# A change to a kernel

A Trainium2 kernel in raw Bass. Each change is traced through the code before it is run; then its result is given, and at the end why.

## The kernel

This version passes the check below. Parts that the changes do not touch are left out, as marked.

~~~python
import concourse.bass as bass
from concourse import mybir
from contextlib import ExitStack, contextmanager
import numpy as np
F32=mybir.dt.float32; F16=mybir.dt.float16; U32=mybir.dt.uint32
ALU=mybir.AluOpType; ACT=mybir.ActivationFunctionType; AX=mybir.AxisListType
NB, NT, KC = 8, 256, 4
DT=0.01; S=1024.0; SW=64.0; US=1.0/(S*SW)
@contextmanager
def cleared(nc, sems):
    yield
    nc.clear_and_free_semaphores(sems)
    nc.all_engine_barrier()
def phase_semaphores(nc, stack):
    own=[]
    stack.enter_context(cleared(nc,own))
    def sem(name):
        own.append(nc.alloc_semaphore(name=name))
        return own[-1]
# ... lines 20 to 26 left out
def looped(e, first, end): return e.bass.Fori(first,end,engines=bass.OrderedEngineSet([e.engine]),hint_back_edge=True)
IND=bass.IndirectOffsetOnAxis
class NS: pass
def consts(nc, K):
    sb=K.sb
    K.ident=sb('ident',[128,128]); K.tri=sb('tri',[128,128]); K.ones=sb('ones',[128,128]); K.iota8=sb('iota8',[128,8])
    s=K.sem('s_consts')
    with nc.Block() as b:
        @b.gpsimd
        def _(e):
            G=nc.gpsimd
            G.memset(K.ident[:],0.0).then_inc(s,1)
            G.memset(K.tri[:],1.0).then_inc(s,1)
            G.memset(K.ones[:],1.0).then_inc(s,1)
            G.iota(K.iota8[:],pattern=[[1,8]],base=0,channel_multiplier=0,allow_small_or_imprecise_dtypes=True).then_inc(s,1)
# ... lines 42 to 48 stand in the diff
        NP=4
        x=side.rearrange('p (i n) -> p i n',n=512); wqk=sb('a_wqk',[128,2,2,64]); wv=sb('a_wv',[128,2,16]); wor=sb('a_wor',[128,16,256]); wos=sb('a_wos',[128,256]); pc=sb('a_pc',[128,4])
        cm=sb('a_cm',[128,4,512]); CB=sb('a_CB',[128,512]); warm=sb('a_warm',[128,8])
        QA=sb('a_QA',[128,2,512]); KA=sb('a_KA',[128,2,512]); QM=sb('a_QM',[128,512]); V4=sb('a_V4',[128,2,4,2,64]); NM=sb('a_NM',[128,4,128])
# ... lines 53 to 69 stand in the diff
                else: e.wait_ge(s_z,3)
                e.dma_start(RS[0:32,n%2],CS[32:64,n%2]).then_inc(s_rs[n%2],16)
                e.dma_start(RS[64:96,n%2],CS[96:128,n%2]).then_inc(s_rs[n%2],16)
        def evicted(e,n):
            if n>0:
                for hh in range(2): e.wait_ge(s_oc[hh],n)
        @b_.tensor
        def _(e):
            def proj(n):
                e.wait_ge(s_xp[n],16)
                if n>=1: e.wait_ge(s_qk,2*n); e.wait_ge(s_mx,8*n)
                evicted(e,4*(n-2))
                for t in range(2):
                    dst=(psP,psX[0])[t]
                    for d in range(2):
# ... lines 85 to 97 stand in the diff
                    o=hh*64; u=n*8+qc*2+hh
                    if u>=2: e.wait_ge(s_mx,u-1)
                    T.matmul(psX[hh][:,:],QA[o:o+34,n%2,qc*128:(qc+1)*128],KA[o:o+34,n%2,:],start=True,stop=True).then_inc(s_X,1)
            def turn_max(n):
                e.wait_ge(s_mx,n*8+8)
                if n>=1: e.wait_ge(s_qm,n)
                for qc in range(4):
                    i=T.transpose(psN[:,qc*128:(qc+1)*128],NM[:,qc,:],K.ident[:])
                i.then_inc(s_nt,1)
            def scores(n,kc):
                if kc==0: e.wait_ge(s_qm,n+1); evicted(e,4*(n-1))
                for hh in range(2):
                    o=hh*64; u=n*8+kc*2+hh
                    if u>=2: e.wait_ge(s_e,u-1)
                    T.matmul(psE[hh][:,:],KA[o:o+34,n%2,kc*128:(kc+1)*128],QM[o:o+34,:],start=True,stop=True).then_inc(s_L,1)
# ... lines 113 to 120 left out
            def outputs(n):
                e.wait_ge(s_ct,n+1); e.wait_ge(s_e,8*min(n+2,NP)); e.wait_ge(s_mx,8*min(n+3,NP))
                for step in range(4):
                    bank=(psE,psX)[step%2]
                    for hh in range(2):
                        o=hh*64
                        if step>=2: e.wait_ge(s_oc[hh],4*n+step-1)
                        if step<2:
                            for i in range(2):
                                sc=step*2+i
                                j=T.matmul(bank[hh][:,i*256:(i+1)*256],CT[o:o+16,n%2,sc*128:(sc+1)*128],wos[o:o+16,:],start=True,stop=True)
                        else: j=T.matmul(bank[hh][:,:],wos[o:o+16,(step-2)*128:(step-1)*128],CT[o:o+16,n%2,:],start=True,stop=True)
# ... lines 133 to 142 stand in the diff
                if more: scan(n+1,0)
                scores(n,1)
                if more: scan(n+1,1)
                context(n,0)
                scores(n,2)
                if more: scan(n+1,2)
                context(n,1)
# ... lines 150 to 156 stand in the diff
        def copy_out(e,op,n,hh,step):
            e.wait_ge(s_o[hh],4*n+step+1)
            b=2*n+hh; src=((psE,psX)[step%2])[hh]
            if step<2: op(C0T[:,2*step:2*step+2,b*256:(b+1)*256],src[:,:].rearrange('p (h t) -> p h t',h=2)).then_inc(s_oc[hh],1)
            else: op(C0N[:,b*2+step-2,:],src[:,:]).then_inc(s_oc[hh],1)
        @b_.scalar
        def _(e):
            A.activation(warm[:],K.iota8[:],ACT.Exp)
            def evac_v(n):
                e.wait_ge(s_vt,n+1)
                if n>=2: e.wait_ge(s_c,(n-2)*4+4)
                else: e.wait_ge(s_z,3)
                A.activation(V4[:,n%2,:,:,0:16],psV[:,0:128].rearrange('p (k h v) -> p k h v',k=4,h=2),ACT.Copy).then_inc(s_v4,1)
            def exps(n,kc):
                for hh in range(2):
                    e.wait_ge(s_L,n*8+kc*2+hh+1)
                    if n>=1: e.wait_ge(s_c,(n-1)*4+kc+1)
                    A.activation(PT[:,kc,hh,:],psE[hh][:,:],ACT.Exp).then_inc(s_e,1)
            def evac_c(n):
                e.wait_ge(s_c,n*4+4)
                if n>=2: e.wait_ge(s_ct,n-1); e.wait_ge(s_rs[n%2],n//2*32)
                A.activation(CS[:,n%2,:],psC[:,:],ACT.Copy).then_inc(s_cs,1)
            act=lambda o,i: A.activation(o,i,ACT.Copy)
            evac_v(0)
            for n in range(NP):
                more=n+1<NP
                if n>=1: evac_c(n-1)
                exps(n,0)
                if more: evac_v(n+1)
                for kc in range(1,4): exps(n,kc)
                if n>=1:
                    for step in range(4): copy_out(e,act,n-1,0,step)
            evac_c(NP-1)
            for step in range(4): copy_out(e,act,NP-1,0,step)
        @b_.gpsimd
# ... lines 192 to 197 stand in the diff
                    for hh in range(2): e.wait_ge(s_o[hh],4*(n-1))
                G.tensor_tensor(CT[:,n%2,:],CS[:,n%2,:],RV[:],ALU.mult).then_inc(s_ct,1)
        @b_.vector
        def _(e):
            V.memset(NM[:],0.0).then_inc(s_z,1)
            e.wait_ge(s_w,48); e.wait_ge(s_z,3); e.wait_ge(s_cm,32)
            def rows_q(n):
                e.wait_ge(s_p,2*n+1)
                V.tensor_scalar(QA[:,n%2,:],psP[:,:],pc[:,3:4],pc[:,2:3],ALU.add,ALU.mult).then_inc(s_qk,1)
            def rows_k(n):
                if n>=1: e.wait_ge(s_qk,n*2)
                V.tensor_scalar(CB[:],cm[:,n,:],pc[:,0:1],pc[:,1:2],ALU.mult,ALU.add).then_inc(s_m,1)
                e.wait_ge(s_m,n+1); e.wait_ge(s_p,2*n+2)
                if n>=2: e.wait_ge(s_L,(n-2)*8+8)
                V.scalar_tensor_tensor(KA[:,n%2,:],psX[0][:,:],pc[:,3:4],CB[:],ALU.add,ALU.mult).then_inc(s_qk,1)
            def maximum(n,qc):
                for hh in range(2):
                    e.wait_ge(s_X,n*8+qc*2+hh+1)
                    if n>=1 and qc==0: e.wait_ge(s_nt,n)
                    V.tensor_reduce(NM[:,qc,hh*64+32:hh*64+33],psX[hh][:,:],AX.X,ALU.max,negate=True).then_inc(s_mx,1)
            def rows_m(n):
                e.wait_ge(s_nt,n+1); e.wait_ge(s_qk,n*2+2)
                if n>=1: e.wait_ge(s_L,n*8)
                V.tensor_tensor(QM[:],psN[:,:],QA[:,n%2,:],ALU.add).then_inc(s_qm,1)
            def recip(n):
# ... lines 223 to 226 left out
                V.tensor_tensor(RV[:],RS[:,n%2,:],cm[:,n,:],ALU.mult).then_inc(s_rv,1)
            cp=lambda o,i: V.tensor_copy(o,i)
            rows_q(0); rows_k(0)
            for qc in range(4): maximum(0,qc)
            for n in range(NP):
# ... lines 232 to 246 stand in the diff
            for step in range(4): copy_out(e,cp,NP-1,1,step)
H=704
def bc(ap,shape): return ap.to_broadcast(shape)
def route(nc, ch, e, K, L, r, s_d, s_exp):
    V=nc.vector; n=L.shape[1]
    up=lambda a: bc(a[:].unsqueeze(2),[128,n,8])
    io=bc(K.iota8[:].unsqueeze(1),[128,n,8])
    ch.step(V.tensor_reduce(r.mx[:],L,AX.X,ALU.max))
    ch.step(V.tensor_tensor(r.d[:],L,up(r.mx),ALU.subtract))
    r.n_d=ch.n
    V.tensor_scalar(r.m[:],r.d[:],0.0,-8.0,ALU.is_ge,ALU.mult).then_inc(s_d,1)
    e.wait_ge(s_d,1)
    ch.step(V.tensor_tensor(r.m[:],r.m[:],io,ALU.add))
    ch.step(V.tensor_reduce(r.idx[:],r.m[:],AX.X,ALU.min))
    ch.step(V.tensor_scalar(r.idx[:],r.idx[:],8.0,None,ALU.add))
    ch.step(V.tensor_tensor(r.oh[:],io,up(r.idx),ALU.is_equal))
    e.wait_ge(s_exp,1)
    ch.step(V.tensor_reduce(r.gate[:],r.ex[:],AX.X,ALU.add))
    ch.step(V.reciprocal(r.gate[:],r.gate[:]))
def route_bufs(sb,t,n):
    r=NS(); r.mx=sb(t+'_mx',[128,n]); r.d=sb(t+'_d',[128,n,8]); r.m=sb(t+'_m',[128,n,8]); r.idx=sb(t+'_idx',[128,n]); r.oh=sb(t+'_oh',[128,n,8]); r.ex=sb(t+'_ex',[128,n,8]); r.gate=sb(t+'_gate',[128,n])
    return r
def moe0(nc, K, XT, s_res, C0T, C0N, side, wm, s_gw, wih_d, wg_d, w13_d, w2a_d, w2b_d, sw13_d, sw2a_d, sw2b_d, xd, oe):
    CAP=256
    with ExitStack() as c:
        sb=lambda n,s,d=F32: c.enter_context(nc.sbuf_tensor(n,s,d)); sem=K.sem
        wg=sb('m_wg',[128,4,8]); w13=[wm[:,0:8*H].rearrange('p (d n) -> p d n',d=4),side[:,0:8*H].rearrange('p (d n) -> p d n',d=4)]; w2=[sb(f'm_w2{i}',[128,6,512]) for i in range(2)]
        lg=sb('m_lg',[8,2048]); r=route_bufs(sb,'m',16)
        pos=sb('m_pos',[128,16,8]); ps1=sb('m_place',[128,16]); keep=sb('m_keep',[128,16]); gk=sb('m_gk',[128,16]); fl=sb('m_fl',[128,16]); sc=sb('m_sc',[128,16],U32); ga=sb('m_ga',[128,16],U32)
        zero=wm[:,8*H:8*H+512]; xr=sb('m_xr',[128,2,512]); XdT=side[:,5632:6656].rearrange('p (d n) -> p d n',d=4); sA=side[:,6656:7680].rearrange('p (s n) -> p s n',s=2); hT=sb('m_hT',[128,6,512]); ob=[side[:,7680:8192],sb('m_ob1',[128,512])[:]]
        ps=[c.enter_context(nc.psum_tensor(f'm_ps{i}',[128,512],F32)) for i in range(8)]
        s_w=sem('m_w'); s_wt=[sem(f'm_wt{i}') for i in range(2)]; s_l=sem('m_l'); s_lc=sem('m_lc'); s_lt=sem('m_lt'); s_ch=sem('m_ch'); s_d=sem('m_d'); s_exp=sem('m_exp')
# ... lines 279 to 281 left out
        V=nc.vector; A=nc.scalar; T=nc.tensor
# ... lines 283 to 286 left out
        def _(e):
# ... lines 288 to 309 left out
        def _(e):
            e.wait_ge(s_zf,16)
            e.wait_ge(s_idx,2)
            for i in range(16):
                e.indirect_dma_start(xd,IND(sc[:,i:i+1],0),C0N[:,i,:],None,bounds_check=2047,oob_is_err=False).then_inc(s_sc,16)
            e.wait_ge(s_sc,256)
            with looped(e,0,8) as ex:
                e.wait_ge(s_xt, ex)
                e.dma_start(xr[:],xd.rearrange('(r s p) n -> r p s n',p=128,s=2)[ex]).then_inc(s_xr,16)
            e.wait_ge(s_oe,256)
            for i in range(16):
                e.indirect_dma_start(C0N[:,i,:],None,oe,IND(ga[:,i:i+1],0),bounds_check=2047,oob_is_err=False).then_inc(s_g[i],16)
        @b_.tensor
        def _(e):
# ... lines 324 to 343 left out
            def shared(k):
                up(lambda d:C0T[:,d,bass.ds(k*512,512)],1,k*6,512)
                e.wait_ge(s_h, k*6+6)
                for dc in range(4):
                    dst=ps[4+dc%2]
# ... lines 349 to 393 left out
        def _(e):
# ... lines 395 to 429 left out
        def _(e):
# ... lines 431 to 462 left out
            for g in range(16):
                e.wait_ge(s_gt,g+1)
                dst=XT[:,:,g*128:(g+1)*128]
                V.tensor_tensor(dst,dst,ps[g%4][:,:].rearrange('p (d n) -> p d n',d=4),ALU.add).then_inc(s_gc,1)
def gates(nc, K, XT, GRZ, HQ, wih, s_gw, whi, wlo, chi, clo, bhn, whh_d, bih_d, bhh_d, wT_d):
    with ExitStack() as c:
        sb=lambda n,s,d=F32: c.enter_context(nc.sbuf_tensor(n,s,d)); sem=phase_semaphores(nc,c)
        V=nc.vector; A=nc.scalar; T=nc.tensor
        wc=sb('g_wc',[128,4,512]); bgi=sb('g_bgi',[128,12]); bhh=sb('g_bhh',[128,12])
        ps=[c.enter_context(nc.psum_tensor(f'w_ps{i}',[128,512],F32)) for i in range(8)]
        s_w=sem('w_in'); s_wc=sem('w_chunk'); s_gi=sem('w_gi'); s_gc=sem('w_gc'); s_sp=sem('w_split'); s_b=sem('w_bias')
# ... lines 474 to 476 left out
        def _(e):
            e.dma_start(bgi[:],bih_d).then_inc(s_w,16)
            e.dma_start(bhh[:],bhh_d).then_inc(s_w,16)
            for i in range(4):
                if i>0: e.wait_ge(s_sp,i*3)
                e.dma_start(wc[:],whh_d[:,:,i*512:(i+1)*512] if i<3 else wT_d).then_inc(s_wc,16)
        @b_.tensor
        def _(e):
            e.wait_ge(s_gw,16)
            with looped(e,0,4) as k:
                for m in range(12):
                    bank=m%4
                    if m<4: e.wait_ge(s_gc, k*12)
                    else: e.wait_ge(s_gc, k*12+m-3)
                    for d in range(4):
                        i=T.matmul(ps[bank][:,:],wih[:,d,m*128:(m+1)*128],XT[:,d,bass.ds(k*512,512)],start=d==0,stop=d==3)
                    i.then_inc(s_gi,1)
        @b_.scalar
        def _(e):
            e.wait_ge(s_b,2)
            with looped(e,0,4) as k:
                for m in range(12):
                    dst=GRZ[:,m,bass.ds(k*2,2),:] if m<8 else HQ[:,m-8,bass.ds(k*2,2),:]
                    e.wait_ge(s_gi, k*12+m+1)
                    A.activation(dst.rearrange('p b t -> p (b t)'),ps[m%4][:,:],ACT.Identity,bias=bgi[:,m:m+1]).then_inc(s_gc,1)
        @b_.vector
        def _(e):
            e.wait_ge(s_w,32)
            V.tensor_tensor(bgi[:,0:8],bgi[:,0:8],bhh[:,0:8],ALU.add).then_inc(s_b,1)
            V.tensor_copy(m4(bhn[:]),bc(bhh[:,8:12].unsqueeze(2),[128,4,8])).then_inc(s_b,1)
            for i in range(4):
                hi=whi[:,:,i*512:(i+1)*512] if i<3 else chi[:]
                lo=wlo[:,:,i*512:(i+1)*512] if i<3 else clo[:]
                e.wait_ge(s_wc,i*16+16)
                V.tensor_scalar(hi,wc[:],SW,None,ALU.mult).then_inc(s_sp,1)
                e.wait_ge(s_sp,i*3+1)
                V.scalar_tensor_tensor(wc[:],wc[:],SW,hi,ALU.mult,ALU.subtract).then_inc(s_sp,1)
                e.wait_ge(s_sp,i*3+2)
                V.tensor_scalar(lo,wc[:],S,None,ALU.mult).then_inc(s_sp,1)
# ... lines 516 to 518 left out
def scan(nc, K, XT, GRZ, HQ, wm, whi, wlo, chi, clo, bhn, cond_d, bias_d, wb_d, bb_d, ar_d, bw_d, wup, wdn, wup_d, wdn_d, s_pw):
    with ExitStack() as c:
        sb=lambda n,s,d=F32: c.enter_context(nc.sbuf_tensor(n,s,d)); sem=phase_semaphores(nc,c)
        V=nc.vector; G=nc.gpsimd; A=nc.scalar; T=nc.tensor
        c0=sb('s_c0',[128,32]); warm=sb('s_warm',[128,32])
# ... lines 524 to 546 left out
        hh=h*EPS/6
# ... lines 548 to 551 left out
        def _(e):
            e.dma_start(c0[:],cond_d).then_inc(s_c,16)
            e.dma_start(bi[:],bias_d).then_inc(s_c,16)
            for t,dr in ((ar,ar_d),(wb,wb_d),(bw,bw_d),(bb[:],bb_d)): e.dma_start(t,dr).then_inc(s_lw,16)
            e.wait_ge(g_h,NT)
            e.dma_start(wup,wup_d).then_inc(s_pw,16)
            e.dma_start(wdn,wdn_d).then_inc(s_pw,16)
        @b.tensor
        def _(e):
# ... lines 561 to 577 left out
            def experts(s):
# ... lines 579 to 589 left out
                if 2<=i<10:
                    for u in (2*(i-2),2*(i-2)+1):
                        dc,d=u//4,u%4
# ... lines 593 to 611 left out
        def _(e):
# ... lines 613 to 653 left out
        def _(e):
# ... lines 655 to 670 left out
        def _(e):
# ... lines 672 to 720 left out
            def experts(s,part):
# ... lines 722 to 728 left out
                    at['mk']=ch.did(V.scalar_tensor_tensor(mk[:],psh[:,128:136],mx[:,0:1],io[:],ALU.is_ge,ALU.mult))
# ... lines 730 to 735 left out
                elif i in (12,13):
                    dc=2*(i-12)+part
# ... lines 738 to 843 left out
def retrieve_experts(nc, K, XT, HQ, wm, mem, s_pw, rows_d, bup_d, bdn_d, wqr_d, keys_d, de_d, ue_d):
    with ExitStack() as c:
        sb=lambda n,s,d=F32: c.enter_context(nc.sbuf_tensor(n,s,d)); sem=phase_semaphores(nc,c)
        V=nc.vector; A=nc.scalar; T=nc.tensor; G=nc.gpsimd
# ... lines 848 to 864 left out
        bank=lambda n: c.enter_context(nc.psum_tensor(n,[128,512],F32))
        psu=[bank('p_up0'),bank('p_up1')]; psd=bank('p_dn'); pss=[[bank(f'p_sim{i}{j}') for j in range(2)] for i in range(2)]; psq=bank('p_pq')
        psz=[psu[0],psu[1],psd]; pst=pss[0]; psw=[psu,pss[1]]; pso=[psd,psq]
        s_w=sem('p_w'); s_kw=sem('p_keys'); s_kb=sem('p_kbd'); s_io=sem('p_iota'); s_m=sem('p_mm'); s_mc=sem('p_mc')
# ... lines 869 to 873 left out
        def _(e):
# ... lines 875 to 904 left out
        def _(e):
            G.iota(ior[:],pattern=[[1,128]],base=0,channel_multiplier=0,allow_small_or_imprecise_dtypes=True).then_inc(s_io,1)
            G.iota(iop[:],pattern=[[1,1]],base=0,channel_multiplier=1,allow_small_or_imprecise_dtypes=True).then_inc(s_io,1)
        @b_.tensor
        def _(e):
# ... lines 910 to 1007 left out
        def _(e):
            def hidden(s,m):
                n=s*8+m//2
                if m%2==0: e.wait_ge(s_u,n+1)
                if m==0 and s>=1: e.wait_ge(s_h,s)
                A.activation(U[:,m,:],psu[n%2][:,(m%2)*256:(m%2+1)*256],ACT.Silu,bias=bup[:,m:m+1]).then_inc(s_uc,1)
# ... lines 1014 to 1063 left out
        def _(e):
# ... lines 1065 to 1130 left out
            def product(n):
                i,q=n//4,n%4
                e.wait_ge(s_t,n+1)
                if q==0: ch.after(at['A1'])
                V.tensor_tensor(A1[:,q*16:(q+1)*16,:],pst[n%2][:,:].rearrange('p (j c) -> p j c',c=32),A1[:,q*16:(q+1)*16,:],ALU.mult).then_inc(s_pr,1)
# ... lines 1136 to 1153 left out
            def result(i):
                e.wait_ge(s_o,i+1)
                x=XT[:,:,i*128:(i+1)*128]
                V.tensor_tensor(x,x,pso[i%2][:,:].rearrange('p (d n) -> p d n',d=4),ALU.add).then_inc(s_x,1)
# ... lines 1158 to 1177 left out
            weights_hot(1)
            pairs_hot(7)
            for i in range(NTL):
                for q in range(3): pairs_hot(4*i+8+q)
# ... lines 1182 to 1209 stand in the diff
                    e.dma_start(RC[hh*32:hh*32+32,n%2,:],CS[hh*64+32:hh*64+33,n%2,:].rearrange('p (a b) -> p a b',a=32)).then_inc(s_rs[n%2],16)
                e.wait_ge(s_rc,n+1)
                e.dma_start(rd[n%2],RC[:,n%2,:]).then_inc(s_rd[n%2],16)
                e.wait_ge(s_rd[n%2],n//2*16+16)
# ... lines 1214 to 1230 stand in the diff
                e.wait_ge(s_xn,b+1)
                if n>=1: e.wait_ge(s_qs,n)
                for d in range(2):
                    i=T.matmul(psP[:,:],wq[:,n%4,d,:],xn[:,d,:],start=d==0,stop=d==1)
                i.then_inc(s_p,1)
            def scan(n,qc):
                if qc==0: e.wait_ge(s_qk,n*2+2)
                for hh in range(2):
                    o=hh*64; u=n*8+qc*2+hh
                    if u>=2: e.wait_ge(s_mx,u-1)
                    T.matmul(psX[hh][:,:],QA[o:o+34,n%2,qc*128:(qc+1)*128],KA[o:o+34,n%2,:],start=True,stop=True).then_inc(s_X,1)
            def turn_max(n):
                e.wait_ge(s_mx,n*8+8)
                if n>=1: e.wait_ge(s_qm,n)
                e.wait_ge(s_xn,(n+1)//4+1 if n<NP-1 else 8)
# ... lines 1246 to 1249 left out
            def turn_v(n):
# ... lines 1251 to 1256 left out
                i.then_inc(s_vt,1)
            def scores(n,kc):
                if kc==0: e.wait_ge(s_qm,n+1)
                for hh in range(2):
                    o=hh*64; u=n*8+kc*2+hh
                    if u>=2: e.wait_ge(s_e,u-1)
                    T.matmul(psE[hh][:,:],KA[o:o+34,n%2,kc*128:(kc+1)*128],QM[o:o+34,:],start=True,stop=True).then_inc(s_L,1)
            def context(n,kc):
                e.wait_ge(s_e,n*8+kc*2+2)
                if kc==0:
                    e.wait_ge(s_v4,n+1)
                    if n>=1: e.wait_ge(s_cs,n)
                for hh in range(2):
                    i=T.matmul(psC[hh*64:hh*64+64,:],V4[:,n%2,kc,hh*64:hh*64+64],PT[:,kc,hh,:],start=kc==0,stop=kc==3)
# ... lines 1271 to 1283 stand in the diff
                more=n+1<NP
                if more: proj(n+1)
                turn_max(n)
                if n>=1: context(n-1,3)
                scores(n,0)
                if more: scan(n+1,0)
                scores(n,1)
                if more: scan(n+1,1)
                context(n,0)
                scores(n,2)
                if more: scan(n+1,2); turn_v(n+1)
                context(n,1)
                scores(n,3)
                if n%4==2 and n//4+1<8: turn_x(n//4+1)
                if more: scan(n+1,3)
                context(n,2)
                if n%4==0 and n>=4: outproj(n//4-1)
            context(NP-1,3)
            outproj(7)
# ... lines 1303 to 1309 stand in the diff
                A.activation(xn[:,0,:],psN[:,:],ACT.Copy)
                A.activation(xn[:,1,:],psV[:,:],ACT.Copy).then_inc(s_xn,1)
            def evac_q(n):
                e.wait_ge(s_qk,n*2+2)
                if n>=1: e.wait_ge(s_vt,n)
                A.activation(qs[:],psP[:,:],ACT.Identity,bias=pc[:,3:4]).then_inc(s_qs,1)
            def evac_v(n):
                e.wait_ge(s_vt,n+1)
                if n>=2: e.wait_ge(s_c,(n-2)*4+4)
                A.activation(V4[:,n%2].rearrange('p a n -> p (a n)'),psV[:,:],ACT.Copy).then_inc(s_v4,1)
            def exps(n,kc):
                for hh in range(2):
                    e.wait_ge(s_L,n*8+kc*2+hh+1)
                    if n>=1: e.wait_ge(s_c,(n-1)*4+kc+1)
                    A.activation(PT[:,kc,hh,:],psE[hh][:,:],ACT.Exp).then_inc(s_e,1)
# ... lines 1325 to 1334 left out
            for n in range(NP):
                more=n+1<NP
# ... lines 1337 to 1345 left out
            evac_c(NP-1)
            evac_o(7)
        @b_.gpsimd
        def _(e):
            G.memset(RS[:],1.0).then_inc(s_z,1)
            for n in range(NP):
                e.wait_ge(s_rb[n%2],n//2*32+32)
                if n%4==0 and n>=4: e.wait_ge(s_o,n//4*2)
                G.tensor_tensor(CT[:,n%4,:],CS[:,n%2,:],RS[:,n%2,:],ALU.mult).then_inc(s_ct,1)
# ... lines 1355 to 1362 stand in the diff
                e.wait_ge(s_p,n+1); e.wait_ge(s_m,n//4*2+2)
                V.scalar_tensor_tensor(QA[:,n%2,:],psP[:,:],pc[:,3:4],RB[:],ALU.add,ALU.mult).then_inc(s_qk,1)
            def rows_k(n):
                if n>=2: e.wait_ge(s_L,(n-2)*8+8)
                V.scalar_tensor_tensor(KA[:,n%2,:],psP[:,:],pc[:,3:4],CB[:],ALU.add,ALU.mult).then_inc(s_qk,1)
            def maximum(n,qc):
                for hh in range(2):
                    e.wait_ge(s_X,n*8+qc*2+hh+1)
                    if n>=1 and qc==0: e.wait_ge(s_nt,n)
                    V.tensor_reduce(NM[:,qc,hh*64+32:hh*64+33],psX[hh][:,:],AX.X,ALU.max,negate=True).then_inc(s_mx,1)
            def rows_m(n):
                e.wait_ge(s_nt,n+1); e.wait_ge(s_qk,n*2+2)
                if n>=1: e.wait_ge(s_L,n*8)
                V.tensor_tensor(QM[:],psN[:,:],QA[:,n%2,:],ALU.add).then_inc(s_qm,1)
# ... lines 1377 to 1380 left out
            for qc in range(4): maximum(0,qc)
            for n in range(NP):
                more=n+1<NP
                if more:
# ... lines 1385 to 1387 left out
                if more:
                    rows_k(n+1)
                    for qc in range(4):
                        maximum(n+1,qc)
# ... lines 1392 to 1477 stand in the diff
    with ExitStack() as c:
        K=NS()
        K.sb=lambda n,s,d=F32: c.enter_context(nc.sbuf_tensor(n,s,d))
        K.sem=lambda n: c.enter_context(nc.semaphore(n))
        consts(nc,K)
        XT=K.sb('XT',[128,4,2048]); s_x=K.sem('s_x')
        xd=nc.dram_tensor('expert_rows',[2048,512],F32,kind='Internal').ap()
# ... lines 1485 to 1494 stand in the diff
            with ExitStack() as c2:
# ... lines 1496 to 1502 stand in the diff
                s_pw=c2.enter_context(nc.semaphore('p_weights'))
                with ExitStack() as c3:
                    sb=lambda n,s,d=F32: c3.enter_context(nc.sbuf_tensor(n,s,d))
                    whi=sb('g_whi',[128,4,1536],F16); wlo=sb('g_wlo',[128,4,1536],F16); chi=sb('k_whi',[128,4,512],F16); clo=sb('k_wlo',[128,4,512],F16); bhn=sb('g_bhn',[128,32])
                    gates(nc,K,XT,GRZ,HQ,wm[:].rearrange('p (d n) -> p d n',d=4),s_gw,whi,wlo,chi,clo,bhn,whh,bih,bhh,couplingT)
# ... lines 1508 to 1520 stand in the diff
    w={k:np.asarray(a) for k,a in w.items()}
    x=np.asarray(x); cond=np.asarray(cond_2048)
    rows=lambda a: a.reshape(-1,128,a.shape[-1]).transpose(1,0,2)
    vec=lambda a: a.reshape(-1,128).T
    wqk0=np.zeros((256,2,64),np.float32); pc0=np.zeros((128,4),np.float32)
    for i,n in enumerate('qk'): wqk0[:,i,0:16]=w[f'L0_cond_W{n}'][1]
    for o in (0,64):
        pc0[o:o+16]=[1,0,0.25,0]; pc0[o+32]=[0,1,0,1]; pc0[o+33]=[1e30,-1e30,1,1]
    wq3=np.zeros((256,4,2,64),np.float32)
    wq3[:,:,:,0:32]=w['L3_cond_Wq'].T.reshape(256,4,2,32)
    pc=np.zeros((128,4),np.float32)
    wo3=np.zeros((128,4,256),np.float32); wo3_=w['L3_cond_Wo'].T.reshape(4,2,32,256)
# ... lines 1533 to 1537 left out
    ins=dict(
        x_nat=x.reshape(8,2,128,512).transpose(2,0,1,3).reshape(128,16,512),
        xT=x.transpose(2,0,1).reshape(4,128,2048).transpose(1,0,2),
        cond=cond, cond32=cond.T.reshape(4,128,8).transpose(1,0,2).reshape(128,32),
        wqk0=rows(wqk0.reshape(256,128)).reshape(128,2,2,64), wv0=rows(w['L0_cond_Wv'][1]), pc0=pc0, wo0=w['L0_cond_Wo'].reshape(16,16,256).transpose(1,0,2),
# ... lines 1543 to 1552 left out
        wq=rows(w['L2_ffn_W_q']),
        keys=w['L2_ffn_keys'].transpose(2,0,3,1).reshape(2,4,2,64,64).transpose(2,3,0,1,4).reshape(128,8,64),
        deT=rows(w['L2_ffn_down_embed'].T), ue=rows(w['L2_ffn_up_embed']),
        wq3=wq3.reshape(2,128,4,128).transpose(1,2,0,3), wo3=wo3, pc=pc,
        ar3=rows(np.concatenate([w['L3_ffn_A'].reshape(512,512),w['L3_ffn_Wr']],0).T), br3=w['L3_ffn_br'].reshape(8,1),
        bw3=rows(w['L3_ffn_B'].transpose(0,2,1).reshape(512,512)))
# ... lines 1559 to 1569 left out
~~~

## The check

Each version is built for the chip and then run in the instruction-level simulator with its race detector on. The run must end, and the outputs must be finite and agree with the reference within bounds. A version can fail by a data race, a semaphore race, a deadlock, NaN or inf, wrong values, a read of memory that it has not written, or a refusal by the build. The simulator fills memory that was never written with NaN and refuses most reads of bytes that still belong to an earlier tile.

## Change 1, to the kernel above

~~~diff
--- before.py
+++ after.py
@@ -42,7 +42,7 @@
             e.wait_ge(s,4)
             G.affine_select(out=K.ident[:],in_=K.ident[:],compare_op=ALU.not_equal,fill=1.0,base=0,pattern=[[-1,128]],channel_multiplier=1)
             G.affine_select(out=K.tri[:],in_=K.tri[:],compare_op=ALU.is_ge,fill=0.0,base=0,pattern=[[1,128]],channel_multiplier=-1)
-def attn0(nc, K, C0T, C0N, side, x_nat, wqk_d, wv_d, wo_d, cond_row, pc_d):
+def attn0(nc, K, XT, s_res, C0T, C0N, side, xT_d, x_nat, wqk_d, wv_d, wo_d, cond_row, pc_d):
     with ExitStack() as c:
         sb=lambda n,s,d=F32: c.enter_context(nc.sbuf_tensor(n,s,d)); sem=phase_semaphores(nc,c)
         V=nc.vector; A=nc.scalar; T=nc.tensor; G=nc.gpsimd
@@ -53,17 +53,18 @@
         PT=sb('a_PT',[128,4,2,512]); CS=sb('a_CS',[128,2,512]); RS=sb('a_RS',[128,2,512]); RV=sb('a_RV',[128,512]); CT=sb('a_CT',[128,2,512])
         ps=[c.enter_context(nc.psum_tensor(f'a_ps{i}',[128,512],F32)) for i in range(8)]
         psE=ps[0:2]; psX=ps[2:4]; psP,psC,psN,psV=ps[4:8]
-        s_w=sem('a_w'); s_cm=sem('a_cm'); s_xp=[sem(f'a_x{i}') for i in range(NP)]; s_p=sem('a_p'); s_qk=sem('a_qk'); s_vt=sem('a_vt'); s_v4=sem('a_v4'); s_z=sem('a_z'); s_wos=sem('a_wos'); s_m=sem('a_m')
+        s_w=sem('a_w'); s_cm=sem('a_cm'); s_xp=[sem(f'a_x{i}') for i in range(NP)]; s_p=sem('a_p'); s_qk=sem('a_qk'); s_vt=sem('a_vt'); s_v4=sem('a_v4'); s_z=sem('a_z'); s_wos=sem('a_wos'); s_wr=sem('a_wsum'); s_m=sem('a_m')
         s_X=sem('a_X'); s_mx=sem('a_mx'); s_nt=sem('a_nt'); s_qm=sem('a_qm'); s_L=sem('a_L'); s_e=sem('a_e'); s_c=sem('a_c'); s_cs=sem('a_cs'); s_rs=[sem(f'a_rs{i}') for i in range(2)]; s_rc=sem('a_rc'); s_rv=sem('a_rv'); s_ct=sem('a_ct')
         s_o=[sem(f'a_o{i}') for i in range(2)]; s_oc=[sem(f'a_oc{i}') for i in range(2)]
         b_=c.enter_context(nc.Block())
         @b_.sync
         def _(e):
+            e.dma_start(x[:,0:4],x_nat[:,0:4]).then_inc(s_xp[0],16)
             for t,d in ((wqk[:],wqk_d),(wv[:],wv_d),(pc[:],pc_d)): e.dma_start(t,d).then_inc(s_w,16)
-            e.dma_start(x[:,0:4],x_nat[:,0:4]).then_inc(s_xp[0],16)
             for hh in range(2): e.dma_start(cm[hh*64:hh*64+64],cond_row.rearrange('(n h) s -> h n s',h=2)[hh].partition_broadcast(64)).then_inc(s_cm,16)
             for n in range(1,NP): e.dma_start(x[:,4*n:4*n+4],x_nat[:,4*n:4*n+4]).then_inc(s_xp[n],16)
             for o in (0,64): e.dma_start(wor[o:o+16],wo_d).then_inc(s_wos,16)
+            e.dma_start(XT[:],xT_d).then_inc(s_res,16)
             for n in range(NP):
                 e.wait_ge(s_cs,n+1)
                 if n>=2: e.wait_ge(s_rv,n-1)
@@ -85,13 +86,13 @@
                         for hh in range(2):
                             i=T.matmul(dst[hh*64:hh*64+64,:],wqk[:,d,t,:],x[:,(2*n+hh)*2+d,:],start=d==0,stop=d==1)
                     i.then_inc(s_p,1)
-                if n>=1: e.wait_ge(s_v4,n)
-                for kc in range(4):
-                    for hh in range(2):
-                        for d in range(2):
-                            u=kc*2+hh
-                            i=T.matmul(psV[:,u*16:u*16+16],x[:,(2*n+hh)*2+d,kc*128:(kc+1)*128],wv[:,d,:],start=d==0,stop=d==1)
-                i.then_inc(s_vt,1)
+            def proj_v(n,kc):
+                if kc==0 and n>=1: e.wait_ge(s_v4,n)
+                for hh in range(2):
+                    for d in range(2):
+                        u=kc*2+hh
+                        i=T.matmul(psV[:,u*16:u*16+16],x[:,(2*n+hh)*2+d,kc*128:(kc+1)*128],wv[:,d,:],start=d==0,stop=d==1)
+                if kc==3: i.then_inc(s_vt,1)
             def scan(n,qc):
                 if qc==0: e.wait_ge(s_qk,n*2+2); evicted(e,4*(n-2))
                 for hh in range(2):
@@ -133,10 +134,12 @@
                         j.then_inc(s_o[hh],1)
             e.wait_ge(s_w,48)
             proj(0)
-            for qc in range(4): scan(0,qc)
+            for qc in range(4): proj_v(0,qc); scan(0,qc)
             for n in range(NP):
                 more=n+1<NP
-                if more: proj(n+1)
+                if more:
+                    proj(n+1)
+                    for kc in range(4): proj_v(n+1,kc)
                 turn_max(n)
                 if n>=1: context(n-1,3)
                 scores(n,0)
@@ -150,7 +153,7 @@
                 scores(n,3)
                 if more: scan(n+1,3)
                 context(n,2)
-                if n==0: e.wait_ge(s_z,5)
+                if n==0: e.wait_ge(s_wr,8)
                 if n>=1: outputs(n-1)
             context(NP-1,3)
             outputs(NP-1)
@@ -192,6 +195,12 @@
         def _(e):
             G.memset(V4[:],1.0).then_inc(s_z,1)
             G.memset(RS[:],1.0).then_inc(s_z,1)
+            e.wait_ge(s_wos,32); e.wait_ge(s_z,3)
+            for k,j in enumerate((8,4,2,1)):
+                for o in (0,64):
+                    if k+o>0: e.wait_ge(s_wr,2*k+o//64)
+                    dst=wor[o:o+16,0:j,:] if j>1 else wos[o:o+16,:].unsqueeze(1)
+                    G.tensor_tensor(dst,wor[o:o+16,0:j,:],wor[o:o+16,j:2*j,:],ALU.add).then_inc(s_wr,1)
             for n in range(NP):
                 e.wait_ge(s_rv,n+1)
                 if n>=2:
@@ -232,15 +241,11 @@
                 more=n+1<NP
                 if more: rows_q(n+1); rows_k(n+1)
                 rows_m(n)
-                if n==0:
-                    e.wait_ge(s_wos,32)
                 if more:
                     for qc in range(4):
                         maximum(n+1,qc)
                         if qc==1 and n>=1: recip(n-1)
                 elif n>=1: recip(n-1)
-                if n==0:
-                    for o in (0,64): V.tensor_reduce(wos[o:o+16,:],wor[o:o+16].rearrange('p j n -> p n j'),AX.X,ALU.add).then_inc(s_z,1)
                 if n>=1:
                     for step in range(4): copy_out(e,cp,n-1,1,step)
             recip(NP-1)
@@ -1182,28 +1187,28 @@
                 weights_hot(i+2)
                 pairs_hot(4*i+11)
                 result(i)
-def attn3(nc, K, XT, CT3, wq_d, wo_d, cond_row, pc_d, rd):
+def attn3(nc, K, XT, CT3, wq_d, wo_d, cond_row, pc_d, rd, ar, br, bw, ar_d, br_d, bw_d, s_fw):
     with ExitStack() as c:
         sb=lambda n,s,d=F32: c.enter_context(nc.sbuf_tensor(n,s,d)); sem=K.sem
         V=nc.vector; A=nc.scalar; T=nc.tensor; G=nc.gpsimd
         NP=32
         wq=sb('t_wq',[128,4,2,128]); wo=sb('t_wo',[128,4,256]); pc=sb('t_pc',[128,4])
         cm=sb('t_cm',[128,8,512]); CB=sb('t_CB',[128,512]); RB=sb('t_RB',[128,512])
-        xb=sb('t_xb',[128,2,4,256]); xn=sb('t_xn',[128,2,512]); qs=sb('t_qs',[128,512])
+        xn=sb('t_xn',[128,2,512]); qs=sb('t_qs',[128,512])
         QA=sb('t_QA',[128,2,512]); KA=sb('t_KA',[128,2,512]); QM=sb('t_QM',[128,512]); V4=sb('t_V4',[128,2,4,128])
         NM=sb('t_NM',[128,4,128]); PT=sb('t_PT',[128,4,2,512]); CS=sb('t_CS',[128,2,512]); RS=sb('t_RS',[128,2,512]); RC=sb('t_RC',[64,2,16]); CT=sb('t_CT',[128,4,512]); warm=sb('t_warm',[128,8])
         ps=[c.enter_context(nc.psum_tensor(f't_ps{i}',[128,512],F32)) for i in range(8)]
         psE=ps[0:2]; psX=ps[2:4]; psP,psC,psN,psV=ps[4:8]
-        s_w=sem('t_w'); s_xb=[sem(f't_xb{i}') for i in range(2)]; s_xt=sem('t_xt'); s_xn=sem('t_xn'); s_m=sem('t_m'); s_p=sem('t_p'); s_qk=sem('t_qk'); s_qs=sem('t_qs'); s_vt=sem('t_vt'); s_v4=sem('t_v4'); s_z=sem('t_z')
+        s_w=sem('t_w'); s_c0=sem('t_cm0'); s_cw=sem('t_cm_wo'); s_xt=sem('t_xt'); s_xn=sem('t_xn'); s_m=sem('t_m'); s_p=sem('t_p'); s_qk=sem('t_qk'); s_qs=sem('t_qs'); s_vt=sem('t_vt'); s_v4=sem('t_v4'); s_z=sem('t_z')
         s_X=sem('t_X'); s_mx=sem('t_mx'); s_nt=sem('t_nt'); s_qm=sem('t_qm'); s_L=sem('t_L'); s_e=sem('t_e'); s_c=sem('t_c'); s_cs=sem('t_cs'); s_rs=[sem(f't_rs{i}') for i in range(2)]; s_rc=sem('t_rc'); s_rd=[sem(f't_rd{i}') for i in range(2)]; s_rb=[sem(f't_rb{i}') for i in range(2)]; s_ct=sem('t_ct'); s_o=sem('t_o'); s_oc=sem('t_oc')
         b_=c.enter_context(nc.Block())
         @b_.sync
         def _(e):
-            for t,dd in ((wq[:],wq_d),(wo[:],wo_d),(pc[:],pc_d),(cm[:],cond_row.partition_broadcast(128))): e.dma_start(t,dd).then_inc(s_w,16)
-            def stage(b):
-                if b>=2: e.wait_ge(s_xt,b-1)
-                e.dma_start(xb[:,b%2],XT[:,:,b*256:(b+1)*256]).then_inc(s_xb[b%2],16)
-            stage(0); stage(1)
+            for t,dd in ((wq[:],wq_d),(pc[:],pc_d)): e.dma_start(t,dd).then_inc(s_w,16)
+            e.dma_start(cm[:,0:1],cond_row[0:1].partition_broadcast(128)).then_inc(s_c0,16)
+            e.dma_start(cm[:,1:8],cond_row[1:8].partition_broadcast(128)).then_inc(s_cw,16)
+            e.dma_start(wo[:],wo_d).then_inc(s_cw,16)
+            for t,dd in ((ar,ar_d),(bw,bw_d),(br[0:8],br_d),(br[64:72],br_d)): e.dma_start(t,dd).then_inc(s_fw,16)
             def sums(n):
                 e.wait_ge(s_cs,n+1)
                 for hh in range(2):
@@ -1214,17 +1219,14 @@
                 if n>=2: e.wait_ge(s_ct,n-1)
                 for hh in range(2):
                     e.dma_start(RS[hh*64:hh*64+32,n%2,:],rd[n%2,hh*32:hh*32+32,:].rearrange('a b -> (a b)').partition_broadcast(32)).then_inc(s_rb[n%2],16)
-            for n in range(NP):
-                sums(n)
-                if n%4==0 and 2<=n//4+1<8: stage(n//4+1)
+            for n in range(NP): sums(n)
         @b_.tensor
         def _(e):
             def turn_x(b):
-                e.wait_ge(s_xb[b%2],b//2*16+16)
                 if b>=1: e.wait_ge(s_v4,b*4); e.wait_ge(s_qm,b*4-1)
                 for m in range(2):
                     for d in range(4):
-                        i=T.transpose([psN,psV][m][:,d*128:(d+1)*128],xb[:,b%2,d,m*128:(m+1)*128],K.ident[:])
+                        i=T.transpose([psN,psV][m][:,d*128:(d+1)*128],XT[:,d,b*256+m*128:b*256+(m+1)*128],K.ident[:])
                 i.then_inc(s_xt,1)
             def proj(n):
                 b=n//4
@@ -1271,13 +1273,15 @@
                 i.then_inc(s_c,1)
             def outproj(b):
                 e.wait_ge(s_ct,b*4+4)
+                if b==0: e.wait_ge(s_cw,32)
                 if b<7: e.wait_ge(s_qm,b*4+5); e.wait_ge(s_v4,b*4+6)
                 for m in range(4):
                     for h in range(4):
                         i=T.matmul([psN,psV][m//2][:,(m%2)*256:(m%2)*256+256],CT[0:96,h,m*128:(m+1)*128],wo[0:96,h,:],start=h==0,stop=h==3)
                     if m%2: i.then_inc(s_o,1)
-            e.wait_ge(s_w,64)
-            turn_x(0); proj(0)
+            turn_x(0)
+            e.wait_ge(s_w,32)
+            proj(0)
             for qc in range(4): scan(0,qc)
             turn_v(0)
             for n in range(NP):
@@ -1303,7 +1307,7 @@
         @b_.scalar
         def _(e):
             A.activation(warm[:],K.iota8[:],ACT.Exp)
-            e.wait_ge(s_w,64)
+            e.wait_ge(s_w,32)
             def evac_x(b):
                 e.wait_ge(s_xt,b+1)
                 if b>=1: e.wait_ge(s_p,b*4)
@@ -1355,8 +1359,9 @@
         @b_.vector
         def _(e):
             V.memset(NM[:],0.0).then_inc(s_z,1)
-            e.wait_ge(s_w,64); e.wait_ge(s_z,2)
+            e.wait_ge(s_w,32); e.wait_ge(s_c0,16); e.wait_ge(s_z,2)
             def masks(b):
+                if b==1: e.wait_ge(s_cw,32)
                 V.tensor_scalar(CB[:],cm[:,b,:],pc[:,0:1],pc[:,1:2],ALU.mult,ALU.add).then_inc(s_m,1)
                 V.tensor_scalar(RB[:],cm[:,b,:],pc[:,2:3],None,ALU.mult).then_inc(s_m,1)
             def rows_q(n):
@@ -1392,86 +1397,107 @@
                         if qc==1 and n>=1: recip(n-1)
                 elif n>=1: recip(n-1)
             recip(NP-1)
-def lora3(nc, K, XT, HT, ar_d, br_d, bw_d):
+def lora3(nc, K, XT, HT, ar, br, bw, s_w, out, s_x):
     with ExitStack() as c:
         sb=lambda n,s,d=F32: c.enter_context(nc.sbuf_tensor(n,s,d)); sem=K.sem
         V=nc.vector; A=nc.scalar; T=nc.tensor
-        ar=sb('f_ar',[128,4,520]); br=sb('f_br',[8,1]); bw=sb('f_bw',[128,4,512])
-        lg=sb('f_lg',[8,2048]); r=route_bufs(sb,'f',16); og=sb('f_og',[128,16,8]); ohT=sb('f_ohT',[8,2048]); ex8=sb('f_ex8',[8,512]); mk=sb('f_mk',[128,4,512]); hm=sb('f_hm',[128,4,512])
+        lg=sb('f_lg',[128,2,512]); r=route_bufs(sb,'f',16); og=sb('f_og',[128,16,8]); ohT=sb('f_ohT',[8,2048]); ex8=sb('f_ex8',[8,512]); mk=sb('f_mk',[128,4,512]); hm=sb('f_hm',[128,2,4,512])
         ps=[c.enter_context(nc.psum_tensor(f'f_ps{i}',[128,512],F32)) for i in range(8)]
-        s_w=sem('f_w'); s_l=sem('f_l'); s_lc=sem('f_lc'); s_lt=sem('f_lt'); s_ch=sem('f_ch'); s_d=sem('f_d'); s_exp=sem('f_exp'); s_oh=sem('f_oh'); s_ot=sem('f_ot'); s_otc=sem('f_otc'); s_e8=sem('f_e8')
+        psH=ps[0:4]; psT=ps[4]; psM=ps[4:6]; psL=ps[6:8]; psO=ps[6:8]
+        s_l=sem('f_l'); s_lc=sem('f_lc'); s_lt=sem('f_lt'); s_ch=sem('f_ch'); s_d=sem('f_d'); s_exp=sem('f_exp'); s_oh=sem('f_oh'); s_ot=sem('f_ot'); s_otc=sem('f_otc'); s_e8=sem('f_e8')
         s_h=sem('f_h'); s_m=sem('f_m'); s_mk=sem('f_mk'); s_hm=sem('f_hm'); s_o=sem('f_o'); s_oc=sem('f_oc')
+        cols=lambda k: slice(k*512,(k+1)*512)
         b_=c.enter_context(nc.Block())
         @b_.sync
         def _(e):
-            for t,d in ((ar,ar_d),(br,br_d),(bw,bw_d)): e.dma_start(t[:],d).then_inc(s_w,16)
+            for k in range(3):
+                e.wait_ge(s_oc,4*k+4)
+                e.dma_start(out[:,:,cols(k)],XT[:,:,cols(k)]).then_inc(s_x,16)
+            for dc in range(4):
+                e.wait_ge(s_oc,12+dc+1)
+                e.dma_start(out[:,dc,cols(3)],XT[:,dc,cols(3)]).then_inc(s_x,16)
+            e.wait_ge(s_x,16*8)
         @b_.tensor
         def _(e):
-            e.wait_ge(s_w,48)
-            for k in range(4):
-                if k>=1: e.wait_ge(s_lc,k)
+            def logits(g):
                 for d in range(4):
-                    i=T.matmul(ps[6][0:8,:],ar[:,d,512:520],HT[:,d,k*512:(k+1)*512],start=d==0,stop=d==3)
+                    for x in range(2):
+                        i=T.matmul(psL[g][x*64:x*64+8,:],ar[:,d,512:520],HT[:,d,cols(2*g+x)],start=d==0,stop=d==3)
                 i.then_inc(s_l,1)
+            def hidden(k,m):
+                if k>=1: e.wait_ge(s_hm,4*k-4+m+1)
+                for d in range(4):
+                    i=T.matmul(psH[m][:,:],ar[:,d,m*128:(m+1)*128],HT[:,d,cols(k)],start=d==0,stop=d==3)
+                i.then_inc(s_h,1)
+            def mask(k,m):
+                if 4*k+m>=2: e.wait_ge(s_mk,4*k+m-1)
+                T.matmul(psM[m%2][:,:],ex8[:,m*128:(m+1)*128],ohT[:,cols(k)],start=True,stop=True).then_inc(s_m,1)
+            def outputs(k,dc):
+                if dc==0: e.wait_ge(s_hm,4*k+4)
+                if 4*k+dc>=2: e.wait_ge(s_oc,4*k+dc-1)
+                for m in range(4):
+                    i=T.matmul(psO[dc%2][:,:],bw[:,m,dc*128:(dc+1)*128],hm[:,k%2,m,:],start=m==0,stop=m==3)
+                i.then_inc(s_o,1)
+            e.wait_ge(s_w,64)
+            logits(0); logits(1)
+            hidden(0,0)
             e.wait_ge(s_lc,4)
-            for i in range(16):
-                j=T.matmul(ps[7][:,i*8:i*8+8],lg[:,i*128:(i+1)*128],K.ident[0:8,0:8],start=True,stop=True)
+            for i in range(8):
+                j=T.matmul(psT[:,i*16:i*16+16],lg[0:72,i//4,(i%4)*128:(i%4+1)*128],K.ident[0:72,:].rearrange('p (x c) -> p x c',x=2)[:,:,0:8],start=True,stop=True)
             j.then_inc(s_lt,1)
+            for m in range(1,4): hidden(0,m)
             e.wait_ge(s_oh,1)
             for k in range(4):
                 for i in range(4):
-                    j=T.matmul(ps[k][0:8,i*128:(i+1)*128],og[:,k*4+i,:],K.ident[:],start=True,stop=True)
+                    j=T.matmul(ps[4+k][0:8,i*128:(i+1)*128],og[:,(k//2*4+i)*2+k%2,:],K.ident[:],start=True,stop=True)
                 j.then_inc(s_ot,1)
-            e.wait_ge(s_otc,4); e.wait_ge(s_e8,1)
-            with looped(e,0,4) as k:
-                cols=bass.ds(k*512,512)
-                for m in range(4):
-                    if m<2: e.wait_ge(s_hm,k*4)
-                    else: e.wait_ge(s_hm,k*4+m-1)
-                    e.wait_ge(s_mk,k*4+m)
-                    for d in range(4):
-                        i=T.matmul(ps[5+m%2][:,:],ar[:,d,m*128:(m+1)*128],HT[:,d,cols],start=d==0,stop=d==3)
-                    i.then_inc(s_h,1)
-                    T.matmul(ps[4][:,:],ex8[:,m*128:(m+1)*128],ohT[:,cols],start=True,stop=True).then_inc(s_m,1)
-                e.wait_ge(s_hm,k*4+4)
-                e.wait_ge(s_oc,k*4)
-                for dc in range(4):
-                    for m in range(4):
-                        i=T.matmul(ps[dc][:,:],bw[:,m,dc*128:(dc+1)*128],hm[:,m,:],start=m==0,stop=m==3)
-                    i.then_inc(s_o,1)
+            e.wait_ge(s_otc,4); e.wait_ge(s_e8,2)
+            for m in range(4): mask(0,m)
+            for m in range(4): hidden(1,m)
+            for k in range(4):
+                if k<3:
+                    for m in range(4): mask(k+1,m)
+                for dc in range(4): outputs(k,dc)
+                if k<2:
+                    for m in range(4): hidden(k+2,m)
         @b_.scalar
         def _(e):
-            e.wait_ge(s_w,48)
-            for k in range(4):
-                e.wait_ge(s_l,k+1)
-                A.activation(lg[:,k*512:(k+1)*512],ps[6][0:8,:],ACT.Identity,bias=br[:,0:1]).then_inc(s_lc,1)
+            e.wait_ge(s_w,64); e.wait_ge(s_e8,2)
+            for g in range(2):
+                e.wait_ge(s_l,g+1)
+                for o in (0,64): A.activation(lg[o:o+8,g,:],psL[g][o:o+8,:],ACT.Identity,bias=br[o:o+8,0:1]).then_inc(s_lc,1)
             e.wait_ge(s_ch,2)
             A.activation(r.ex[:],r.d[:],ACT.Exp).then_inc(s_exp,1)
             for k in range(4):
                 e.wait_ge(s_ot,k+1)
-                A.activation(ohT[:,k*512:(k+1)*512],ps[k][0:8,:],ACT.Copy,scale=1.0/64).then_inc(s_otc,1)
-            with looped(e,0,4) as k:
+                A.activation(ohT[:,cols(k)],ps[4+k][0:8,:],ACT.Copy,scale=1.0/64).then_inc(s_otc,1)
+            for k in range(4):
                 for m in range(4):
                     e.wait_ge(s_m,k*4+m+1)
-                    e.wait_ge(s_hm,k*4)
-                    A.activation(mk[:,m,:],ps[4][:,:],ACT.Copy).then_inc(s_mk,1)
+                    if k>=1: e.wait_ge(s_hm,4*k-4+m+1)
+                    A.activation(mk[:,m,:],psM[m%2][:,:],ACT.Copy).then_inc(s_mk,1)
         @b_.vector
         def _(e):
+            V.memset(lg[0:72],0.0).then_inc(s_e8,1)
             V.tensor_copy(ex8[:].rearrange('p (x r) -> p x r',r=64),bc(K.ident[0:8,0:8].unsqueeze(2),[8,8,64])).then_inc(s_e8,1)
             ch=Chain(e,s_ch,0)
             e.wait_ge(s_lt,1)
-            route(nc,ch,e,K,ps[7][:,0:128].rearrange('p (i x) -> p i x',x=8),r,s_d,s_exp)
+            route(nc,ch,e,K,psT[:,0:128].rearrange('p (i x) -> p i x',x=8),r,s_d,s_exp)
             V.tensor_tensor(og[:],r.oh[:],bc(r.gate[:].unsqueeze(2),[128,16,8]),ALU.mult).then_inc(s_oh,1)
-            with looped(e,0,4) as k:
-                cols=bass.ds(k*512,512)
+            def product(k):
                 for m in range(4):
+                    e.wait_ge(s_mk,k*4+m+1)
                     e.wait_ge(s_h,k*4+m+1)
-                    e.wait_ge(s_mk,k*4+m+1)
-                    e.wait_ge(s_o,k*4)
-                    V.tensor_tensor(hm[:,m,:],ps[5+m%2][:,:],mk[:,m,:],ALU.mult).then_inc(s_hm,1)
+                    if k>=2: e.wait_ge(s_o,4*k-4)
+                    V.tensor_tensor(hm[:,k%2,m,:],psH[m][:,:],mk[:,m,:],ALU.mult).then_inc(s_hm,1)
+            def result(k):
                 for dc in range(4):
                     e.wait_ge(s_o,k*4+dc+1)
-                    V.tensor_tensor(XT[:,dc,cols],ps[dc][:,:],XT[:,dc,cols],ALU.add).then_inc(s_oc,1)
+                    V.tensor_tensor(XT[:,dc,cols(k)],psO[dc%2][:,:],XT[:,dc,cols(k)],ALU.add).then_inc(s_oc,1)
+            product(0)
+            for k in range(4):
+                if k<3: product(k+1)
+                result(k)
 def decoder_layers(nc, x_nat, xT, cond, cond32, wqk0, wv0, pc0, wo0, wg, w13, w2a, w2b, sw13, sw2a, sw2b,
                    wih, whh, bih, bhh, wb, bb, ar1, bw1, couplingT, bias32, wup, bup, wdn, bdn, wq, keys, deT, ue,
                    wq3, wo3, pc, ar3, br3, bw3, out):
@@ -1485,10 +1511,6 @@
         rows=nc.dram_tensor('expert_places',[16,8192],F16,kind='Internal').ap()
         rd=nc.dram_tensor('sum_rows',[2,64,16],F32,kind='Internal').ap()
         oe=nc.dram_tensor('expert_out',[2048,512],F32,kind='Internal').ap()
-        with nc.Block() as b:
-            @b.sync
-            def _(e):
-                e.dma_start(XT[:],xT).then_inc(s_x,16)
         with ExitStack() as c1:
             HQ=c1.enter_context(nc.sbuf_tensor('HQ',[128,4,8,256],F32))
             v4=lambda a: a[:].rearrange('p d (b t) -> p d b t',b=NB)
@@ -1496,7 +1518,7 @@
                 GRZ=c2.enter_context(nc.sbuf_tensor('GRZ',[128,8,8,256],F32))
                 flat=GRZ[:].rearrange('p m b t -> p (m b t)')
                 C0T=HQ[:].rearrange('p d b t -> p d (b t)'); C0N=flat[:,0:8192].rearrange('p (i n) -> p i n',n=512); side=flat[:,8192:16384]
-                attn0(nc,K,C0T,C0N,side,x_nat,wqk0,wv0,wo0,cond,pc0)
+                attn0(nc,K,XT,s_x,C0T,C0N,side,xT,x_nat,wqk0,wv0,wo0,cond,pc0)
                 wm=c2.enter_context(nc.sbuf_tensor('wm',[128,6144],F32)); s_gw=K.sem('s_gw')
                 moe0(nc,K,XT,s_x,C0T,C0N,side,wm[:],s_gw,wih,wg,w13,w2a,w2b,sw13,sw2a,sw2b,xd,oe)
                 wup_s=flat[:,0:8192].rearrange('p (d n) -> p d n',d=4); wdn_s=flat[:,8192:12288].rearrange('p (c n) -> p c n',c=16)
@@ -1508,13 +1530,9 @@
                     scan(nc,K,v4(XT),GRZ,HQ,wm[:],whi,wlo,chi,clo,bhn,cond32,bias32,wb,bb,ar1,bw1,wup_s,wdn_s,wup,wdn,s_pw)
                 QT=HQ[:].rearrange('p d b t -> p d (b t)')
                 retrieve_experts(nc,K,XT,QT,wm[:],flat,s_pw,rows,bup,bdn,wq,keys,deT,ue)
-            attn3(nc,K,XT,QT,wq3,wo3,cond,pc,rd)
-            lora3(nc,K,XT,QT,ar3,br3,bw3)
-            with nc.Block() as b:
-                @b.sync
-                def _(e):
-                    e.dma_start(out,XT[:]).then_inc(s_x,16)
-                    e.wait_ge(s_x,32)
+            ar=c1.enter_context(nc.sbuf_tensor('f_ar',[128,4,520],F32)); br=c1.enter_context(nc.sbuf_tensor('f_br',[128,1],F32)); bw=c1.enter_context(nc.sbuf_tensor('f_bw',[128,4,512],F32)); s_fw=K.sem('f_w')
+            attn3(nc,K,XT,QT,wq3,wo3,cond,pc,rd,ar[:],br[:],bw[:],ar3,br3,bw3,s_fw)
+            lora3(nc,K,XT,QT,ar,br,bw,s_fw,out,s_x)
 def kernel(x, cond_2048, **w):
     import concourse.bacc as bacc
     from concourse.bass_utils import run_bass_kernel_spmd
~~~

### Trace

1. Hunks in order.
- `attn0` signature gains `XT, s_res, xT_d`.
- New semaphore `s_wr`; the `x[:,0:4]` DMA moves first; `XT` is loaded on `s_res`.
- `proj` loses its V part to `proj_v(n,kc)`: `psV`, `s_v4`, `s_vt`.
- The tensor order interleaves `proj_v(0,qc)` with `scan(0,qc)`.
- The tensor wait `s_z>=5` becomes `s_wr>=8`.
- GpSimd gains an add tree on `wor` into `wos`.
- Vector loses the `s_wos` wait and two `tensor_reduce`.
- `attn3`: `xb` and `s_xb` go; `s_c0`, `s_cw`, `s_fw` arrive; `cm` and `wo` loads split; `ar, bw, br` load here.
- `turn_x` reads `XT`; `outproj(0)` and `masks(1)` wait `s_cw>=32`; `s_w` waits become 32.
- `lora3` is rewritten: `lg[128,2,512]`, `hm[128,2,4,512]`, `psH=ps[0:4]`, `psT=ps[4]`, `psM=ps[4:6]`, `psL=psO=ps[6:8]`, output DMAs on `s_x`.
- `decoder_layers` loses the load block and the store block.

2. `s_x` count. The old code had one load and one store, each 16, and waited `s_x>=32`. So the left-out `moe0` lines do not increment it. `retrieve_experts` receives no `s_x` argument, so its `s_x` is a local name. New count: 16 from the `XT` load, 3×16 from the `k` loop, 4×16 from the `dc` loop, total 128. The wait is `16*8` = 128. They agree. `s_x` comes from `K.sem`, so the clear at the end of `attn0` leaves it alone.

3. `proj_v` and `psV`. Groups write disjoint columns `u*16`, each opened and closed by `d=0,1` before the next starts, so a later start clears no open group. `evac_v(n)` waits `s_vt>=n+1`, raised at `kc==3`; matmuls complete in program order per the Trainium skill, TensorE page. `proj_v(n+1,0)` waits `s_v4>=n+1`. Deadlock question: `scan(0,0)` waits `s_qk>=2`, which needs only `s_p>=2` from `proj(0)`. `scan(0,1)` waits `s_mx>=1,2`, which vector gives after `rows_k(0)`. None depends on `s_vt`. Reads of `x` follow `s_xp[n]>=16` in `proj(n)`.

4. GpSimd tree. `s_z`: vector memset 1, two GpSimd memsets 2, so `s_z>=3` is met. Trips:
- k=0, o=0: no wait, rows 0:8 += rows 8:16, `s_wr`=1.
- k=0, o=64: waits 1, gives 2.
- k=1, o=0: waits 2. k=2, o=64: waits 5.
- k=3, o=0: waits 6, writes `wos[0:16]` as [16,1,256]. k=3, o=64: waits 7, gives 8.
Each add waits for its predecessor's completion. 16→8→4→2→1 sums all sixteen rows, equal to the removed reduce. Operands are fp32 SBUF starting at partition 0 or 64, both inputs at the same start. Tensor waits `s_wr>=8` before `outputs(0)`. The tree needs only DMAs and memsets, so no cycle forms.

5. `attn3` semaphores. `s_w` holds two DMAs, waited at 32. `s_c0` holds one, at 16. `s_cw` holds two, always waited at 32. `s_fw` holds four, waited at 64. Each wait is the full count. `masks(0)` reads `cm[:,0]` after `s_c0`; `masks(1)` and later follow `s_cw>=32` on the same engine. `outproj(0)` is reached at n=4 with `b=0`, so `wo` is guarded. `turn_x(0)` reads only `XT` and `K.ident`. `XT` was last written in `retrieve_experts`, whose `phase_semaphores` exit ends in `all_engine_barrier`. The lines of `evac_o` are left out; the signature passes `CT3` as its target. The new `ar, br, bw` are allocated in `c1` after `c2` closed, past that barrier. Space: `xb` frees 8 KiB, the three tensors add about 16.3 KiB; the total is not formed here.

6. Routing layout. `logits(g)` writes partitions 0:8 and 64:72 of one bank, with two groups interleaved and both using start. The Trainium skill, PSUM page, states that groups in different quadrants of one bank are independent; these are quadrants 0 and 2. `lg[0:72]` is zeroed by vector; scalar waits `s_e8>=2` before writing it, and tensor reads after `s_lc>=4`, downstream of that. `br[0:8]` and `br[64:72]` are both loaded. The moving operand `ident[0:72]` viewed `x=2`, `[:,:,0:8]` picks columns 0:8 and 64:72. Output column `i*16+x*8+c` holds `lg[x*64+c]`, for chunk `2*(i//4)+x`, block `i%4`. Route index is `2i+x`. For chunk k, block i: `(k//2*4+i)*2+k%2`. Test k=3, i=1: index 11, so i=5, x=1, g=1, block 1, chunk 3. Correct.

7. Banks 4 to 7 at the start. `psT` is written after `s_lc>=4`. Vector reads `L` in its first two chain steps; `s_oh` comes later on vector, and tensor waits it before overwriting `ps[4]`. `ps[6], ps[7]` were read by scalar before `s_lc>=4`. `mask(0,0)` follows `s_otc>=4`, so all four `ohT` copies are done, which also frees `ps[6:8]` for `outputs(0,0)`. Is `r.d` safe? Scalar reads it after `s_ch>=2`, and vector writes it no more.

8. Steady loop, with u=4k+m.
- `mask` u waits `s_mk>=u-1`: copy u-2, same bank, is done.
- `hidden(k,m)` waits `s_hm>=4k-3+m`: `product(k-1,m)` has read `psH[m]`.
- The `mk` copy waits the same value before overwriting `mk[:,m]`.
- `product(k)` for k=2 waits `s_o>=4`: `outputs(0)` has read `hm[:,0]`. For k=3 it waits 8.
- `outputs` u waits `s_oc>=u-1`: result u-2, same bank, is done.
- `s_h` order is hidden 0,1,2,3, matching `k*4+m+1`.

9. Deadlock question. Tensor: mask0, hidden1, mask1, out0, hidden2, mask2, out1, hidden3, mask3, out2, out3. Vector: prod0, prod1, res0, prod2, res1, prod3, res2, res3.
- `outputs(0,2)` needs `s_oc>=1`, after prod1. prod1 needs hidden1 and mask1, both issued earlier. Its `mk` copies need `s_hm` 1 to 4 from prod0.
- `mask(2,0)` needs `s_mk>=7`, from prod0 only. `mask(2,2)` needs `s_mk>=9`, needing `s_hm>=5` from prod1, which is done.
- `outputs(1,0)` needs `s_hm>=8`, `s_oc>=3`. `outputs(1,2)` needs `s_oc>=5`, after prod2, which needs hidden2, mask2, `s_o>=4`, all earlier.
- `outputs(2,2)` needs `s_oc>=9`, after prod3, needing hidden3, mask3, `s_o>=8`. `mask(3,3)` needs `s_mk>=14`, needing `s_hm>=10` from prod2. Met.
No cycle appears.

10. Same-engine neighbours. prod(k+2,m) rewrites `hm` slot k%2 after `s_o`, downstream of the earlier write. Results touch disjoint `XT` slices. Output DMA k waits `s_oc>=4k+4`; the last four wait 13 to 16, one per `dc`. The `XT` load in `attn0` has no wait inside `attn0` and nothing there touches `XT`. The `moe0` wait on `s_res` is left out; its value of 16 is unchanged by the move.

11. No certain fault was found. The riskiest new access is the `lg[0:72]` matmul read, closed by `V.memset(lg[0:72],0.0)` with scalar's `e.wait_ge(s_e8,2)` and tensor's `e.wait_ge(s_lc,4)`. Open risks remain in SBUF space, in the 8-column output at partition 64, and in the `XT` DMA outstanding at the end of the `attn0` block. The forecast is a pass.

Verdict before the run: it passes the check (chance of passing: 66 in 100).

### Result

The version passed the check. It also gave the right result on a Trainium2 chip.

## Why change 1 passed

A near version failed with a data race:

~~~text
PsumBankConflict: PSUM bank conflict (core 0): PE WRITE(f_ps4) and the earlier PE WRITE(f_ps4) both use PSUM bank 4, partitions 0-31, and nothing orders them: the earlier instruction is PE instruction #70600 and engine PE is only synchronized with PE instructions through #70592. PSUM collision: two Tensor Engine matmuls from different row tiles (stationary operands at SBUF partitions 0 and 64, tiling mode 32x128) write the same PSUM bank quadrant (partitions 0-127 and 0-127) without ordering. The PE array runs different row tiles of one tiling mode concurrently; on trn2 this is NRT error 1004 (PSUM_COLLISION) at 4 or more fp32 columns per matmul and silently wrong sums at 1-2 columns.
[cut]
~~~

From that version to this one:

~~~diff
--- before.py
+++ after.py
@@ -1443,7 +1443,6 @@
             hidden(0,0)
             e.wait_ge(s_lc,4)
-            for i in range(16):
-                k=i//4; o=k%2*64
-                j=T.matmul(psT[:,i*8:i*8+8],lg[o:o+8,k//2,(i%4)*128:(i%4+1)*128],K.ident[o:o+8,o:o+8],start=True,stop=True)
+            for i in range(8):
+                j=T.matmul(psT[:,i*16:i*16+16],lg[0:72,i//4,(i%4)*128:(i%4+1)*128],K.ident[0:72,:].rearrange('p (x c) -> p x c',x=2)[:,:,0:8],start=True,stop=True)
             j.then_inc(s_lt,1)
             for m in range(1,4): hidden(0,m)
@@ -1451,7 +1450,7 @@
             for k in range(4):
                 for i in range(4):
-                    j=T.matmul(ps[4+k][0:8,i*128:(i+1)*128],og[:,k*4+i,:],K.ident[:],start=True,stop=True)
+                    j=T.matmul(ps[4+k][0:8,i*128:(i+1)*128],og[:,(k//2*4+i)*2+k%2,:],K.ident[:],start=True,stop=True)
                 j.then_inc(s_ot,1)
-            e.wait_ge(s_otc,4); e.wait_ge(s_e8,1)
+            e.wait_ge(s_otc,4); e.wait_ge(s_e8,2)
             for m in range(4): mask(0,m)
             for m in range(4): hidden(1,m)
@@ -1464,5 +1463,5 @@
         @b_.scalar
         def _(e):
-            e.wait_ge(s_w,64)
+            e.wait_ge(s_w,64); e.wait_ge(s_e8,2)
             for g in range(2):
                 e.wait_ge(s_l,g+1)
@@ -1480,4 +1479,5 @@
         @b_.vector
         def _(e):
+            V.memset(lg[0:72],0.0).then_inc(s_e8,1)
             V.tensor_copy(ex8[:].rearrange('p (x r) -> p x r',r=64),bc(K.ident[0:8,0:8].unsqueeze(2),[8,8,64])).then_inc(s_e8,1)
             ch=Chain(e,s_ch,0)
~~~

The riskiest place is the turn of the logits into `psT`, which is `ps[4]`. The change packs two chunks into `lg` at partitions 0:8 and 64:72. The near version turned them with sixteen matmuls on `lg[o:o+8,...]`, `o=k%2*64`, all into `psT`, with no wait between them. The message names that pair's kind: two PE writes to `f_ps4` from stationary operands at SBUF partitions 0 and 64, in tiling mode 32x128.

The rule stands in the message and in the Trainium skill, PSUM page: different row tiles of one tiling mode may not write the same PSUM bank quadrant at the same time, and software must order them.

The passing line uses `lg[0:72,i//4,...]` against `K.ident[0:72,:]`, so all eight matmuls start at partition 0, in one row tile. This needs rows 8:64 to be defined. `V.memset(lg[0:72],0.0)` writes them, scalar waits `s_e8>=2` before filling `lg`, and tensor waits `s_lc>=4`. The `og` index `(k//2*4+i)*2+k%2` follows the new order.

Similar lines stand in the passing kernel. In `logits(g)` both groups share one row tile and write different quadrants. In `attn0`, `scan`, `scores` and `outputs` send `o=0` and `o=64` to separate banks by `hh`.

The trace in hindsight. The forecast was right, but no step tested the risk that the near version exposed. Step 6 checked the `lg[0:72]` matmul for index mapping and written bytes, and applied the quadrant rule to `logits` only; it never asked whether the `psT` writes share a row tile. Steps 6, 8 and 9 carried the pass. One number in step 5 is false: `ar`, `br` and `bw` add 8320 + 4 + 8192 = 16516 bytes per partition, about 16.1 KiB, not 16.3 KiB; the forecast did not depend on it. Step 2 inferred the behaviour of left-out `moe0` lines from the old wait of 32; steps 5 and 10 rested on left-out `evac_o` and `s_res` lines. The result settles all three doubts of step 11: SBUF space, the output at partition 64, and the outstanding `XT` DMA.

To carry over. When a change packs data at SBUF partitions 0 and 64 and feeds the halves to short matmuls, check whether matmuls from the two row tiles write one PSUM bank without a wait. When one matmul spans both halves instead, check who writes the rows between them.
